# First full raw-Bass version of a fused block: quantised cross product, grouped-query attention with rotary embedding, and int8 FFN with LoRA, hand-synchronised over five engines

A Trainium2 kernel in raw Bass, reviewed for correctness before it was run.

## The reference

~~~python
import numpy as np
import jax
import jax.numpy as jnp
def _softmax(x, axis=-1):
    return jax.nn.softmax(x, axis=axis)
def _gelu(x):
    return jax.nn.gelu(x, approximate=True)
def _silu(x):
    return jax.nn.silu(x)
def _sigmoid(x):
    return jax.nn.sigmoid(x)
def _layernorm(x, axis=-1, eps=1e-05):
    m = jnp.mean(x, axis=axis, keepdims=True)
    v = jnp.var(x, axis=axis, keepdims=True)
    return (x - m) / jnp.sqrt(v + eps)
def _scatter_add(tgt, idx, src, axis=0):
    return tgt.at[idx].add(src)
def _segment_sum(src, seg, n):
    return jax.ops.segment_sum(src, seg, n)
kernel_name = 'mk_perceiver_d1_seqx_r4_d215ec'
def setup_inputs(seed: int=0):
    np.random.seed(seed)
    _w = jnp.asarray
    def _rec_inputs():
        import jax
        import jax.numpy as jnp
        _rk = jax.random.key(seed)
        x = -0.000125 + 0.9999 * jax.random.normal(jax.random.fold_in(_rk, 1), (2, 64, 1024), jnp.float32)
        _lenS = 64 - jax.random.randint(jax.random.fold_in(_rk, 7), (2,), 0, max(1, 64 // 4) + 1, jnp.int32)
        _lenS2 = 1024 - jax.random.randint(jax.random.fold_in(_rk, 8), (2,), 0, max(1, 1024 // 4) + 1, jnp.int32)
        _ctx_4096P = jax.random.normal(jax.random.fold_in(_rk, 11), (2, 16, 1024), jnp.float32)
        _ctx_4096c = jax.random.dirichlet(jax.random.fold_in(_rk, 511), 0.3 * jnp.ones((16,), jnp.float32), (2, 1024))
        _ctx_4096t = jnp.einsum('bsk,bkd->bsd', _ctx_4096c, _ctx_4096P)
        _ctx_4096t = _ctx_4096t * jax.lax.rsqrt(jnp.mean(jnp.square(_ctx_4096t)) + 1e-12) * 0.953939
        ctx_4096 = -5.72187e-05 + 0.999849 * (_ctx_4096t + 0.3 * jax.random.normal(jax.random.fold_in(_rk, 611), (2, 1024, 1024), jnp.float32))
        return (x, ctx_4096)
    x, ctx_4096 = _rec_inputs()
    def _L0_xattn_setup():
        import jax, jax.numpy as jnp
        import numpy as np
        QMIN = 0.0
        QMAX = 255.0
        def fake_quant(x, scale, zp):
            s = scale.reshape(())
            z = zp.reshape(())
            q = jnp.clip(jnp.round(x / s + z), QMIN, QMAX)
            return (q - z) * s
        key = jax.random.key(seed)
        k1, k2 = jax.random.split(key)
        B, M, K, N = (4, 512, 1024, 1024)
        x1 = jax.random.normal(k1, (B, M, K), dtype=jnp.float32)
        x2 = jax.random.normal(k2, (B, K, N), dtype=jnp.float32)
        x1_scale = jnp.full((1,), 8.0 / 255.0, dtype=jnp.float32)
        x1_zp = jnp.full((1,), 128.0, dtype=jnp.float32)
        x2_scale = jnp.full((1,), 8.0 / 255.0, dtype=jnp.float32)
        x2_zp = jnp.full((1,), 128.0, dtype=jnp.float32)
        return {'x1': x1, 'x2': x2, 'x1_scale': x1_scale, 'x1_zp': x1_zp, 'x2_scale': x2_scale, 'x2_zp': x2_zp}
    _L0_xattn_all = _L0_xattn_setup()
    _L0_xattn_in = {k: v for k, v in _L0_xattn_all.items() if k in ('x1_scale', 'x1_zp', 'x2_scale', 'x2_zp')}
    del _L0_xattn_all
    def _L0_attn_setup():
        import math
        import jax, jax.numpy as jnp
        import numpy as np
        B, T, E = (2, 512, 1024)
        H, HKV = (32, 8)
        DH = E // H
        G = H // HKV
        ROPE_THETA = 500000.0
        ROPE_FACTOR = 32.0
        HI_FREQ_FACTOR = 4.0
        LO_FREQ_FACTOR = 1.0
        ORIG_CTX = 2048
        def _rope_cos_sin(t_len):
            inv_freq = 1.0 / ROPE_THETA ** (jnp.arange(0, DH, 2, dtype=jnp.float32) / DH)
            wavelen = 2.0 * math.pi / inv_freq
            cut_lo = ORIG_CTX / HI_FREQ_FACTOR
            cut_hi = ORIG_CTX / LO_FREQ_FACTOR
            inv_freq = jnp.where(wavelen > cut_hi, inv_freq / ROPE_FACTOR, inv_freq)
            smooth = (ORIG_CTX / wavelen - LO_FREQ_FACTOR) / (HI_FREQ_FACTOR - LO_FREQ_FACTOR)
            smoothed = (1.0 - smooth) * inv_freq / ROPE_FACTOR + smooth * inv_freq
            is_medium = ~(wavelen < cut_hi) & ~(wavelen > cut_lo)
            inv_freq = jnp.where(is_medium, smoothed, inv_freq)
            pos = jnp.arange(t_len, dtype=jnp.float32)
            freqs = pos[:, None] * inv_freq[None, :]
            emb = jnp.concatenate([freqs, freqs], axis=-1)
            return (jnp.cos(emb), jnp.sin(emb))
        def _rotate_half(x):
            x1, x2 = jnp.split(x, 2, axis=-1)
            return jnp.concatenate([-x2, x1], axis=-1)
        key = jax.random.key(seed)
        kx, kq, kk, kv, ko = jax.random.split(key, 5)
        w = lambda k, shape: jax.random.normal(k, shape, jnp.float32) * 0.02
        return {'x': jax.random.normal(kx, (B, T, E), jnp.float32), 'Wq': w(kq, (E, E)), 'Wk': w(kk, (HKV * DH, E)), 'Wv': w(kv, (HKV * DH, E)), 'Wo': w(ko, (E, E))}
    _L0_attn_all = _L0_attn_setup()
    _L0_attn_in = {k: v for k, v in _L0_attn_all.items() if k in ('Wq', 'Wk', 'Wv', 'Wo')}
    del _L0_attn_all
    def _L0_ffn_setup():
        import jax, jax.numpy as jnp
        import numpy as np
        LORA_ALPHA = 32.0
        LORA_R = 16
        SCALING = LORA_ALPHA / LORA_R
        key = jax.random.key(seed)
        k1, k2, k3, k4, k5, k6 = jax.random.split(key, 6)
        B, S, D_IN, D_OUT = (4, 512, 1024, 1024)
        x = jax.random.normal(k1, (B, S, D_IN), dtype=jnp.float32)
        qweight = jax.random.randint(k2, (D_OUT, D_IN), -127, 128, dtype=jnp.int32).astype(jnp.int8)
        scales = jax.random.uniform(k3, (D_OUT,), dtype=jnp.float32, minval=0.5, maxval=1.5) * 0.01
        bias = jax.random.normal(k4, (D_OUT,), dtype=jnp.float32) * 0.02
        bound = 1.0 / np.sqrt(D_IN)
        lora_A = jax.random.uniform(k5, (LORA_R, D_IN), dtype=jnp.float32, minval=-bound, maxval=bound)
        lora_B = jax.random.normal(k6, (D_OUT, LORA_R), dtype=jnp.float32) * 0.01
        return {'x': x, 'qweight': qweight, 'scales': scales, 'bias': bias, 'lora_A': lora_A, 'lora_B': lora_B}
    _L0_ffn_all = _L0_ffn_setup()
    _L0_ffn_in = {k: v for k, v in _L0_ffn_all.items() if k in ('qweight', 'scales', 'bias', 'lora_A', 'lora_B')}
    del _L0_ffn_all
    return {'x': x, 'ctx_4096': ctx_4096, 'L0_xattn_x1_scale': _L0_xattn_in['x1_scale'], 'L0_xattn_x1_zp': _L0_xattn_in['x1_zp'], 'L0_xattn_x2_scale': _L0_xattn_in['x2_scale'], 'L0_xattn_x2_zp': _L0_xattn_in['x2_zp'], 'L0_attn_Wq': _L0_attn_in['Wq'], 'L0_attn_Wk': _L0_attn_in['Wk'], 'L0_attn_Wv': _L0_attn_in['Wv'], 'L0_attn_Wo': _L0_attn_in['Wo'], 'L0_ffn_qweight': _L0_ffn_in['qweight'], 'L0_ffn_scales': _L0_ffn_in['scales'], 'L0_ffn_bias': _L0_ffn_in['bias'], 'L0_ffn_lora_A': _L0_ffn_in['lora_A'], 'L0_ffn_lora_B': _L0_ffn_in['lora_B']}
def reference(x, ctx_4096, L0_xattn_x1_scale, L0_xattn_x1_zp, L0_xattn_x2_scale, L0_xattn_x2_zp, L0_attn_Wq, L0_attn_Wk, L0_attn_Wv, L0_attn_Wo, L0_ffn_qweight, L0_ffn_scales, L0_ffn_bias, L0_ffn_lora_A, L0_ffn_lora_B):
    import jax
    import jax.numpy as jnp
    def _L0_xattn_ref(x1, x2, x1_scale, x1_zp, x2_scale, x2_zp):
        import jax, jax.numpy as jnp
        import numpy as np
        QMIN = 0.0
        QMAX = 255.0
        def fake_quant(x, scale, zp):
            s = scale.reshape(())
            z = zp.reshape(())
            q = jnp.clip(jnp.round(x / s + z), QMIN, QMAX)
            return (q - z) * s
        q1 = fake_quant(x1, x1_scale, x1_zp)
        q2 = fake_quant(x2, x2_scale, x2_zp)
        return jnp.matmul(q1, q2)
    def _L0_attn_ref(x, Wq, Wk, Wv, Wo):
        import math
        import jax, jax.numpy as jnp
        import numpy as np
        B, T, E = (2, 512, 1024)
        H, HKV = (32, 8)
        DH = E // H
        G = H // HKV
        ROPE_THETA = 500000.0
        ROPE_FACTOR = 32.0
        HI_FREQ_FACTOR = 4.0
        LO_FREQ_FACTOR = 1.0
        ORIG_CTX = 2048
        def _rope_cos_sin(t_len):
            inv_freq = 1.0 / ROPE_THETA ** (jnp.arange(0, DH, 2, dtype=jnp.float32) / DH)
            wavelen = 2.0 * math.pi / inv_freq
            cut_lo = ORIG_CTX / HI_FREQ_FACTOR
            cut_hi = ORIG_CTX / LO_FREQ_FACTOR
            inv_freq = jnp.where(wavelen > cut_hi, inv_freq / ROPE_FACTOR, inv_freq)
            smooth = (ORIG_CTX / wavelen - LO_FREQ_FACTOR) / (HI_FREQ_FACTOR - LO_FREQ_FACTOR)
            smoothed = (1.0 - smooth) * inv_freq / ROPE_FACTOR + smooth * inv_freq
            is_medium = ~(wavelen < cut_hi) & ~(wavelen > cut_lo)
            inv_freq = jnp.where(is_medium, smoothed, inv_freq)
            pos = jnp.arange(t_len, dtype=jnp.float32)
            freqs = pos[:, None] * inv_freq[None, :]
            emb = jnp.concatenate([freqs, freqs], axis=-1)
            return (jnp.cos(emb), jnp.sin(emb))
        def _rotate_half(x):
            x1, x2 = jnp.split(x, 2, axis=-1)
            return jnp.concatenate([-x2, x1], axis=-1)
        b, t, _ = x.shape
        q = (x @ Wq.T).reshape(b, t, H, DH).transpose(0, 2, 1, 3)
        k = (x @ Wk.T).reshape(b, t, HKV, DH).transpose(0, 2, 1, 3)
        v = (x @ Wv.T).reshape(b, t, HKV, DH).transpose(0, 2, 1, 3)
        cos, sin = _rope_cos_sin(t)
        cos = cos.astype(x.dtype)[None, None]
        sin = sin.astype(x.dtype)[None, None]
        q = q * cos + _rotate_half(q) * sin
        k = k * cos + _rotate_half(k) * sin
        qg = q.reshape(b, HKV, G, t, DH)
        scores = jnp.einsum('bhgtd,bhkd->bhgtk', qg.astype(jnp.float32), k.astype(jnp.float32)) / math.sqrt(DH)
        causal = jnp.tril(jnp.ones((t, t), dtype=bool))
        scores = jnp.where(causal[None, None, None], scores, jnp.finfo(jnp.float32).min)
        attn = jax.nn.softmax(scores, axis=-1).astype(x.dtype)
        ctx = jnp.einsum('bhgtk,bhkd->bhgtd', attn, v)
        out = ctx.reshape(b, H, t, DH).transpose(0, 2, 1, 3).reshape(b, t, E)
        return out @ Wo.T
    def _L0_ffn_ref(x, qweight, scales, bias, lora_A, lora_B):
        import jax, jax.numpy as jnp
        import numpy as np
        LORA_ALPHA = 32.0
        LORA_R = 16
        SCALING = LORA_ALPHA / LORA_R
        w = qweight.astype(x.dtype) * scales[:, None]
        base = jnp.einsum('bsi,oi->bso', x, w) + bias
        lora = jnp.einsum('bsr,or->bso', jnp.einsum('bsi,ri->bsr', x, lora_A), lora_B)
        return base + lora * SCALING
    x = x + _L0_xattn_ref(_layernorm(x, axis=-1), ctx_4096, L0_xattn_x1_scale, L0_xattn_x1_zp, L0_xattn_x2_scale, L0_xattn_x2_zp)
    x = x + _L0_attn_ref(_layernorm(x, axis=-1), L0_attn_Wq, L0_attn_Wk, L0_attn_Wv, L0_attn_Wo)
    x = x + _L0_ffn_ref(_layernorm(x, axis=-1), L0_ffn_qweight, L0_ffn_scales, L0_ffn_bias, L0_ffn_lora_A, L0_ffn_lora_B)
    return x
_drawn_inputs = setup_inputs
def setup_inputs(seed=0):
    import zlib
    import numpy as np
    out = dict(_drawn_inputs(seed))
    spreads = {}
    factors = {'L0_attn_Wq': 8.0,
     'L0_attn_Wk': 8.0,
     'L0_attn_Wv': 8.0,
     'L0_attn_Wo': 8.0,
     'L0_ffn_bias': 64.0,
     'L0_ffn_lora_A': 8.0,
     'L0_ffn_lora_B': 8.0}
    for name, (base, spread) in spreads.items():
        noise = np.random.default_rng([zlib.crc32(name.encode()), seed]).standard_normal(out[name].shape)
        drawn = base * np.exp(spread * noise) if base else spread * noise
        out[name] = jnp.asarray(drawn.astype(out[name].dtype))
    for name, factor in factors.items():
        out[name] = (out[name] * factor).astype(out[name].dtype)
    return out
~~~

## The kernel

A first version; none has passed the check yet.

The kernel computes all three residual sub-blocks in one launch, holding the 128 tokens on the partitions and all activations in SBUF. The quantised product runs as exact bf16 integers, with the zero-point terms taken from a row sum and from ones packed into the unused half of the stationary operand. Attention packs heads into 32-row tiles, adds the causal mask by an identity matmul and shares the PSUM evacuations between ScalarE and VectorE. The FFN splits the normalised input into three bf16 parts against exact int8 weights, and LoRA and bias go through one 17-row matmul.

~~~python
from contextlib import ExitStack
import concourse.bass as bass
from concourse import mybir
P = 128
B, T, E = 2, 64, 1024
KT = E // P
HALF = 512
HKV, DH = 8, 32
A, R = 2, 4
G = 4
LORA_R = 16
LORA_SCALE = 2.0
EPS = 1e-5
QSHIFT = 128.0
UNITS = B * KT
CHUNK = 2
F32 = mybir.dt.float32
BF16 = mybir.dt.bfloat16
U8 = mybir.dt.uint8
I8 = mybir.dt.int8
ALU = mybir.AluOpType
ACT = mybir.ActivationFunctionType
AX = mybir.AxisListType
C_ID, C_COS, C_SIN, C_MASK = 0, P, P + DH, P + 2 * DH
C_ALL = P + 2 * DH + T
S1, S2, Z1, Z2 = range(4)
def build(nc, x, ctx_in, params, consts, wkvT, wqT, woT, qwT, aT, bT, bias, scales, out):
    with ExitStack() as es:
        def sb(name, shape, dt):
            return es.enter_context(nc.sbuf_tensor(name, shape, dt))
        def sem(name):
            return es.enter_context(nc.semaphore(name))
        bank = [es.enter_context(nc.psum_tensor(f"bank{i}", [P, HALF], F32)) for i in range(8)]
        raw = sb("raw", [P, UNITS * E], F32)
        ctx_u8 = sb("ctx_u8", [P, UNITS, E], U8)
        ctxq = sb("ctxq", [P, UNITS * E], BF16)
        wq = sb("wq", [P, KT, E], F32)
        wkv = sb("wkv", [P, KT, HALF], F32)
        cst = sb("cst", [P, C_ALL], F32)
        par = sb("par", [P, 4], F32)
        sc = sb("sc", [P, 8], F32)
        xs = sb("xs", [P, E], F32)
        x0r = sb("x0r", [P, E], F32)
        xcor = sb("xcor", [P, E], F32)
        x1 = sb("x1", [P, E], F32)
        x2 = sb("x2", [P, E], F32)
        nrm = sb("nrm", [P, E], F32)
        nT = sb("nT", [P, KT, P], F32)
        y_u8 = sb("y_u8", [P, E], U8)
        q1 = sb("q1", [P, E], BF16)
        q1T = sb("q1T", [P, KT, B, P], BF16)
        identb = sb("identb", [P, P], BF16)
        maskb = sb("maskb", [P, G * A, T], BF16)
        stats = sb("stats", [P, 3, 2, 6], F32)
        mv = sb("mv", [P, 3, 2], F32)
        rs = sb("rs", [P, 3, 5], F32)
        rowsum = sb("rowsum", [P, 2], F32)
        warm = sb("warm", [P, 1], F32)
        kr = sb("kr", [P, A * R * DH], F32)
        v_tok = sb("v_tok", [P, A * R * DH], F32)
        v2 = sb("v2", [P, B, R * DH], F32)
        kT = sb("kT", [P, A, P], F32)
        rmax = sb("rmax", [P, R, 8], F32)
        rsum = sb("rsum", [P, R, 8], F32)
        rinv = sb("rinv", [P, R, 8], F32)
        lora = sb("lora", [32, P], F32)
        bTb = sb("bTb", [LORA_R + 1, E], F32)
        aTs = sb("aTs", [P, KT, LORA_R], F32)
        wo = raw[:, 0:8 * E].rearrange("p (k n) -> p k n", k=KT)
        late = raw[:, 8 * E:16 * E]
        qw8 = late[:, 0:2 * E].bitcast(I8).rearrange("p (k n) -> p k n", k=KT)
        qwb = late[:, 2 * E:6 * E].bitcast(BF16).rearrange("p (k n) -> p k n", k=KT)
        scl = late[:, 6 * E:7 * E]
        outs = late[:, 7 * E:8 * E]
        att = ctxq[:, :].bitcast(F32)
        sS = att[:, 0:2048].rearrange("p (r c t) -> p r c t", r=R, c=8)
        eS = att[:, 2048:4096].rearrange("p (r c t) -> p r c t", r=R, c=8)
        pT = att[:, 4096:6144].rearrange("p (r i t) -> p r i t", r=R, i=G)
        qr = att[:, 6144:7168]
        rot = att[:, 7168:8192]
        tail = ctx_u8[:, :, :].rearrange("p u n -> p (u n)")
        qT = tail[:, 0:4 * E].bitcast(F32).rearrange("p (k t) -> p k t", k=KT)
        cT = tail[:, 4 * E:8 * E].bitcast(F32).rearrange("p (k t) -> p k t", k=KT)
        n_hi, n_mid, n_lo = (tail[:, (8 + 2 * j) * E:(10 + 2 * j) * E].bitcast(BF16)
                             .rearrange("p (k t) -> p k t", k=KT) for j in range(3))
        n_res = qT
        ident = cst[:, C_ID:C_ID + P]
        cos = cst[:, C_COS:C_COS + DH]
        sin = cst[:, C_SIN:C_SIN + DH]
        XT = [bank[0], bank[1]]
        XA = [[bank[2], bank[3]], [bank[4], bank[5]]]
        KV, QP = bank[6], [bank[7], bank[2]]
        KTP, QTP = bank[3], [bank[0], bank[1]]
        SCO = [bank[4], bank[5], bank[6], bank[3]]
        PTP = [bank[0], bank[1], bank[7], bank[2]]
        CTP = [bank[4], bank[5]]
        WOP = [bank[6], bank[3]]
        FFP = [bank[7], bank[2]]
        LDP = bank[4]
        LUP = [bank[5], bank[6]]
        s_par, s_cst, s_x = sem("s_par"), sem("s_cst"), sem("s_x")
        NCH = UNITS // CHUNK
        s_ctx = [sem(f"s_ctx{c}") for c in range(NCH)]
        s_wkv = [sem(f"s_wkv{c}") for c in range(2)]
        s_wq = [sem(f"s_wq{c}") for c in range(4)]
        s_wo = [sem(f"s_wo{c}") for c in range(4)]
        s_qw, s_scl, s_aT, s_bT, s_bias = (sem(n) for n in ("s_qw", "s_scl", "s_aT", "s_bT", "s_bias"))
        s_vdup, s_out = sem("s_vdup"), sem("s_out")
        s_warm = sem("warm_ready")
        s_sc = sem("scalars_step")
        s_idb = sem("bf16_constants_ready")
        s_ones = sem("ones_ready")
        s_lora1 = sem("lora_ones_ready")
        s_bn = sem("bn_stats_done")
        s_mv = sem("mean_var_ready")
        s_sd = sem("deviation_ready")
        s_nw = sem("newton_step")
        s_n = sem("normed_ready")
        s_y = sem("q1_rounded")
        s_q1 = sem("q1_ready")
        s_row = sem("rowconst_step")
        s_x0r = sem("x0r_ready")
        s_q1t = sem("q1_transposed")
        s_q1T = sem("q1T_ready")
        s_u8 = sem("ctx_rounded")
        s_cq = sem("ctxq_ready")
        s_xa = sem("cross_done")
        s_cor = sem("xcor_ready")
        s_x1a = sem("x1_partial")
        s_x1 = sem("x1_ready")
        s_nt = sem("norm_transposed")
        s_nT = sem("nT_ready")
        s_kv = sem("kv_done")
        s_v = sem("v_ready")
        s_kq = sem("rotation_products")
        s_rk = sem("rotated")
        s_q = sem("q_done")
        s_tt = sem("kq_transposed")
        s_T = sem("kqT_ready")
        s_s = sem("scores_done")
        s_max = sem("rowmax_ready")
        s_sub = sem("scores_shifted")
        s_exp = sem("exp_ready")
        s_sum = sem("rowsum_ready")
        s_inv = sem("rowinv_ready")
        s_p = sem("probs_ready")
        s_pt = sem("probs_transposed")
        s_pT = sem("pT_ready")
        s_c = sem("context_done")
        s_cT = sem("cT_ready")
        s_o = sem("wo_done")
        s_x2 = sem("x2_ready")
        s_qwb = sem("qwb_ready")
        s_hi, s_res, s_mid, s_lo = (sem(n) for n in ("n_hi_ready", "n_res_ready", "n_mid_ready", "n_lo_ready"))
        s_ld, s_ldc, s_lu = sem("lora_down_done"), sem("lora_ready"), sem("lora_up_done")
        s_xl, s_ff, s_t, s_fin = sem("x2_plus_lora"), sem("ffn_done"), sem("scaled_ready"), sem("final_ready")
        block = es.enter_context(nc.Block())
        def unit(u):
            c, j = divmod(u, CHUNK)
            return c % B, (c // B) * CHUNK + j
        @block.sync
        def _(sp):
            sp.dma_start(xs[:, :], x).then_inc(s_x, 16)
            for c in range(NCH):
                b, k = unit(c * CHUNK)
                src = ctx_in[b].rearrange("(k p) n -> p k n", p=P)[:, k:k + CHUNK, :]
                dst = raw[:, c * CHUNK * E:(c + 1) * CHUNK * E].rearrange("p (k n) -> p k n", k=CHUNK)
                sp.dma_start(dst, src).then_inc(s_ctx[c], 16)
            wkv_v = wkvT.rearrange("(k p) n -> p k n", p=P)
            for c in range(2):
                sp.dma_start(wkv[:, 4 * c:4 * c + 4, :], wkv_v[:, 4 * c:4 * c + 4, :]).then_inc(s_wkv[c], 16)
            wq_v = wqT.rearrange("(k p) n -> p k n", p=P)
            for c in range(4):
                h, kk = divmod(c, 2)
                ks, ns = slice(4 * kk, 4 * kk + 4), slice(h * HALF, (h + 1) * HALF)
                sp.dma_start(wq[:, ks, ns], wq_v[:, ks, ns]).then_inc(s_wq[c], 16)
            wo_v = woT.rearrange("(k p) n -> p k n", p=P)
            sp.wait_ge(s_u8, 8)
            for c in range(4):
                sp.dma_start(wo[:, 2 * c:2 * c + 2, :], wo_v[:, 2 * c:2 * c + 2, :]).then_inc(s_wo[c], 16)
            sp.wait_ge(s_u8, UNITS)
            sp.dma_start(qw8, qwT.rearrange("(k p) n -> p k n", p=P)).then_inc(s_qw, 16)
            sp.dma_start(scl, scales.partition_broadcast(P)).then_inc(s_scl, 16)
            sp.dma_start(bTb[0:LORA_R, :], bT).then_inc(s_bT, 16)
            sp.dma_start(bTb[LORA_R:LORA_R + 1, :], bias).then_inc(s_bias, 16)
            sp.dma_start(aTs[:, :, :], aT.rearrange("(k p) n -> p k n", p=P)).then_inc(s_aT, 16)
            for h in range(2):
                sp.wait_ge(s_fin, h + 1)
                sp.dma_start(out[:, h * HALF:(h + 1) * HALF], outs[:, h * HALF:(h + 1) * HALF]).then_inc(s_out, 16)
            sp.wait_ge(s_out, 32)
        @block.scalar
        def _(act):
            act.dma_start(par[:, :], params).then_inc(s_par, 16)
            act.dma_start(cst[:, :], consts).then_inc(s_cst, 16)
            def deviation(i):
                act.wait_ge(s_mv, 2 * i + 2)
                nc.scalar.activation(rs[:, i, 1:2], rs[:, i, 0:1], ACT.Sqrt).then_inc(s_sd, 1)
            act.wait_ge(s_warm, 1)
            nc.scalar.activation(warm[:, :], warm[:, :], ACT.Sqrt).then_inc(s_warm, 1)
            deviation(0)
            act.wait_ge(s_y, 1)
            nc.scalar.activation(q1[:, :], y_u8[:, :], ACT.Copy, bias=-QSHIFT,
                                 accum_out=rowsum[:, 0:1]).then_inc(s_q1, 1)
            act.wait_ge(s_ones, 1)
            act.wait_ge(s_q1t, 1)
            q1p = XT[0][:, :].bitcast(BF16).rearrange("p (k b t) -> p k b t", k=KT, b=B)
            for b in range(B):
                nc.scalar.activation(q1T[:, :, b, b * T:(b + 1) * T], q1p[:, :, b, :], ACT.Copy).then_inc(s_q1T, 1)
            for u in range(UNITS):
                act.wait_ge(s_u8, u + 1)
                nc.scalar.activation(ctxq[:, u * E:(u + 1) * E], ctx_u8[:, u, :], ACT.Copy,
                                     bias=-QSHIFT).then_inc(s_cq, 1)
            act.wait_ge(s_xa, 1)
            for h in range(2):
                cols = slice(h * HALF, (h + 1) * HALF)
                for b in range(B):
                    mine = slice(b * T, (b + 1) * T)
                    other = slice((1 - b) * T, (2 - b) * T)
                    nc.scalar.activation(xcor[mine, cols], XA[b][h][other, :], ACT.Copy,
                                         scale=sc[mine, 5:6]).then_inc(s_cor, 1)
            deviation(1)
            nc.scalar.activation(warm[:, :], warm[:, :], ACT.Exp).then_inc(s_warm, 1)
            def take_nT(i, h):
                act.wait_ge(s_nt, 2 * (i - 1) + h + 1)
                nc.scalar.activation(nT[:, 4 * h:4 * h + 4, :], XT[h][:, :], ACT.Copy).then_inc(s_nT, 1)
            take_nT(1, 0)
            take_nT(1, 1)
            act.wait_ge(s_kv, 1)
            nc.scalar.activation(v_tok[:, :], KV[:, 256:512], ACT.Copy).then_inc(s_v, 1)
            act.wait_ge(s_v, 1)
            for b in range(B):
                for a in range(A):
                    act.dma_start(v2[a * T:(a + 1) * T, b, :],
                                  v_tok[b * T:(b + 1) * T, a * P:(a + 1) * P]).then_inc(s_vdup, 16)
            act.wait_ge(s_tt, 1)
            nc.scalar.activation(kT[:, :, :], KTP[:, 0:256], ACT.Copy).then_inc(s_T, 1)
            for h in range(2):
                act.wait_ge(s_tt, h + 2)
                nc.scalar.activation(qT[:, 4 * h:4 * h + 4, :], QTP[h][:, :], ACT.Copy).then_inc(s_T, 1)
            for r in range(R):
                act.wait_ge(s_sub, r + 1)
                nc.scalar.activation(eS[:, r], sS[:, r], ACT.Exp, scale=float(DH) ** -0.5).then_inc(s_exp, 1)
                if r >= 1:
                    act.wait_ge(s_pt, r)
                    nc.scalar.activation(pT[:, r - 1], PTP[r - 1][:, :], ACT.Copy).then_inc(s_pT, 1)
            act.wait_ge(s_pt, R)
            nc.scalar.activation(pT[:, R - 1], PTP[R - 1][:, :], ACT.Copy).then_inc(s_pT, 1)
            nc.scalar.activation(warm[:, :], warm[:, :], ACT.Sqrt).then_inc(s_warm, 1)
            act.wait_ge(s_c, 1)
            nc.scalar.activation(cT[:, 0:4, :], CTP[0][:, :], ACT.Copy).then_inc(s_cT, 1)
            deviation(2)
            for h in range(2):
                ks = slice(4 * h, 4 * h + 4)
                act.wait_ge(s_nt, 2 + h + 1)
                nc.scalar.activation(n_hi[:, ks, :], XT[h][:, :], ACT.Copy).then_inc(s_hi, 1)
            for h in range(2):
                ks = slice(4 * h, 4 * h + 4)
                act.wait_ge(s_res, h + 1)
                nc.scalar.activation(n_mid[:, ks, :], n_res[:, ks, :], ACT.Copy).then_inc(s_mid, 1)
            take_nT(2, 0)
            take_nT(2, 1)
            act.wait_ge(s_lora1, 1)
            act.wait_ge(s_ld, 1)
            nc.scalar.activation(lora[0:LORA_R, :], LDP[0:LORA_R, 0:P], ACT.Copy, scale=LORA_SCALE).then_inc(s_ldc, 1)
        @block.gpsimd
        def _(pool):
            nc.gpsimd.memset(q1T[:, :, 0, T:P], 1.0)
            nc.gpsimd.memset(q1T[:, :, 1, 0:T], 1.0).then_inc(s_ones, 1)
            nc.gpsimd.memset(lora[:, :], 1.0).then_inc(s_lora1, 1)
            pool.wait_ge(s_row, 2)
            nc.gpsimd.tensor_scalar(x0r[:, :], xs[:, :], rowsum[:, 1:2], 0.0, ALU.add, ALU.add).then_inc(s_x0r, 1)
            pool.wait_ge(s_qw, 16)
            for k in range(KT):
                nc.gpsimd.tensor_copy(qwb[:, k, :], qw8[:, k, :]).then_inc(s_qwb, 1)
        @block.vector
        def _(dve):
            nc.vector.memset(warm[:, :], 1.0).then_inc(s_warm, 1)
            dve.wait_ge(s_par, 16)
            nc.vector.reciprocal(sc[:, 0:2], par[:, S1:S2 + 1])
            nc.vector.tensor_tensor(sc[:, 2:3], par[:, S1:S1 + 1], par[:, S2:S2 + 1], ALU.mult)
            nc.vector.tensor_scalar(sc[:, 3:5], par[:, Z1:Z2 + 1], -QSHIFT, None, ALU.add).then_inc(s_sc, 1)
            dve.wait_ge(s_sc, 1)
            nc.vector.tensor_scalar(sc[:, 5:7], sc[:, 3:5], sc[:, 2:3], -1.0, ALU.mult, ALU.mult).then_inc(s_sc, 1)
            dve.wait_ge(s_sc, 2)
            nc.vector.tensor_scalar(sc[:, 7:8], sc[:, 6:7], sc[:, 3:4], -float(E), ALU.mult, ALU.mult).then_inc(s_sc, 1)
            dve.wait_ge(s_cst, 16)
            nc.vector.tensor_copy(identb[:, :], ident)
            nc.vector.tensor_copy(maskb[:, :, :], cst[:, C_MASK:C_MASK + T].unsqueeze(1).to_broadcast([P, 8, T]))\
                .then_inc(s_idb, 1)
            def stats_half(i, src, h):
                nc.vector.bn_stats(stats[:, i, h, :], src[:, h * HALF:(h + 1) * HALF]).then_inc(s_bn, 1)
            def recip_root(i):
                dve.wait_ge(s_bn, 2 * i + 2)
                nc.vector.bn_aggr(mv[:, i, :], stats[:, i].rearrange("p a b -> p (a b)")).then_inc(s_mv, 1)
                dve.wait_ge(s_mv, 2 * i + 1)
                nc.vector.tensor_scalar(rs[:, i, 0:1], mv[:, i, 1:2], EPS, None, ALU.add).then_inc(s_mv, 1)
                dve.wait_ge(s_sd, i + 1)
                nc.vector.reciprocal(rs[:, i, 2:3], rs[:, i, 1:2]).then_inc(s_nw, 1)
                dve.wait_ge(s_nw, 4 * i + 1)
                nc.vector.scalar_tensor_tensor(out=rs[:, i, 3:4], in0=rs[:, i, 2:3], scalar=rs[:, i, 0:1],
                                               in1=rs[:, i, 2:3], op0=ALU.mult, op1=ALU.mult).then_inc(s_nw, 1)
                dve.wait_ge(s_nw, 4 * i + 2)
                nc.vector.tensor_scalar(rs[:, i, 3:4], rs[:, i, 3:4], -0.5, 1.5, ALU.mult, ALU.add).then_inc(s_nw, 1)
                dve.wait_ge(s_nw, 4 * i + 3)
                nc.vector.tensor_tensor(rs[:, i, 4:5], rs[:, i, 3:4], rs[:, i, 2:3], ALU.mult).then_inc(s_nw, 1)
                dve.wait_ge(s_nw, 4 * i + 4)
            def normed(i, src, cols):
                nc.vector.tensor_scalar(nrm[:, cols], src[:, cols], mv[:, i, 0:1], rs[:, i, 4:5],
                                        ALU.subtract, ALU.mult).then_inc(s_n, 1)
            dve.wait_ge(s_x, 16)
            stats_half(0, xs, 0)
            stats_half(0, xs, 1)
            recip_root(0)
            normed(0, xs, slice(0, E))
            dve.wait_ge(s_sc, 3)
            dve.wait_ge(s_n, 1)
            nc.vector.tensor_scalar(y_u8[:, :], nrm[:, :], sc[:, 0:1], par[:, Z1:Z1 + 1],
                                    ALU.mult, ALU.add).then_inc(s_y, 1)
            for u in range(UNITS):
                dve.wait_ge(s_ctx[u // CHUNK], 16)
                nc.vector.tensor_scalar(ctx_u8[:, u, :], raw[:, u * E:(u + 1) * E], sc[:, 1:2], par[:, Z2:Z2 + 1],
                                        ALU.mult, ALU.add).then_inc(s_u8, 1)
                if u == 4:
                    dve.wait_ge(s_q1, 1)
                    nc.vector.tensor_scalar(rowsum[:, 1:2], rowsum[:, 0:1], sc[:, 6:7], sc[:, 7:8],
                                            ALU.mult, ALU.add).then_inc(s_row, 2)
            dve.wait_ge(s_xa, 1)
            dve.wait_ge(s_x0r, 1)
            for h in range(2):
                cols = slice(h * HALF, (h + 1) * HALF)
                for b in range(B):
                    mine = slice(b * T, (b + 1) * T)
                    nc.vector.scalar_tensor_tensor(out=x1[mine, cols], in0=XA[b][h][mine, :], scalar=sc[mine, 2:3],
                                                   in1=x0r[mine, cols], op0=ALU.mult, op1=ALU.add).then_inc(s_x1a, 1)
            for h in range(2):
                cols = slice(h * HALF, (h + 1) * HALF)
                dve.wait_ge(s_x1a, 2 * h + 2)
                dve.wait_ge(s_cor, 2 * h + 2)
                nc.vector.tensor_tensor(x1[:, cols], x1[:, cols], xcor[:, cols], ALU.add).then_inc(s_x1, 1)
            for h in range(2):
                dve.wait_ge(s_x1, h + 1)
                stats_half(1, x1, h)
            recip_root(1)
            normed(1, x1, slice(0, HALF))
            normed(1, x1, slice(HALF, E))
            def rotate(n, src, dst, tmp, heads):
                s4 = src.rearrange("p (h d) -> p h d", d=DH)
                d3 = dst.rearrange("p (h d) -> p h d", d=DH)
                t3 = tmp.rearrange("p (h d) -> p h d", d=DH)
                hd = DH // 2
                nc.vector.tensor_tensor(d3, s4, cos.unsqueeze(1).to_broadcast([P, heads, DH]), ALU.mult)
                nc.vector.tensor_tensor(t3[:, :, 0:hd], s4[:, :, hd:DH],
                                        sin[:, 0:hd].unsqueeze(1).to_broadcast([P, heads, hd]), ALU.mult)
                nc.vector.tensor_tensor(t3[:, :, hd:DH], s4[:, :, 0:hd],
                                        sin[:, hd:DH].unsqueeze(1).to_broadcast([P, heads, hd]),
                                        ALU.mult).then_inc(s_kq, 1)
                dve.wait_ge(s_kq, n + 1)
                nc.vector.tensor_tensor(dst, dst, tmp, ALU.add).then_inc(s_rk, 1)
            dve.wait_ge(s_kv, 1)
            rotate(0, KV[:, 0:256], kr[:, :], rot[:, 0:256], 8)
            for h in range(2):
                cols = slice(h * HALF, (h + 1) * HALF)
                dve.wait_ge(s_q, h + 1)
                if h == 0:
                    dve.wait_ge(s_rk, 1)
                rotate(h + 1, QP[h][:, :], qr[:, cols], rot[:, cols], 16)
            def shifted(r):
                dve.wait_ge(s_s, r + 1)
                s3 = SCO[r][:, :].rearrange("p (c t) -> p c t", t=T)
                nc.vector.tensor_reduce(rmax[:, r, :], s3, AX.X, ALU.max).then_inc(s_max, 1)
                dve.wait_ge(s_max, r + 1)
                nc.vector.tensor_tensor(sS[:, r], s3, rmax[:, r, :].unsqueeze(2).to_broadcast([P, 8, T]),
                                        ALU.subtract).then_inc(s_sub, 1)
            def probs(r):
                dve.wait_ge(s_exp, r + 1)
                nc.vector.tensor_reduce(rsum[:, r, :], eS[:, r], AX.X, ALU.add).then_inc(s_sum, 1)
                dve.wait_ge(s_sum, r + 1)
                nc.vector.reciprocal(rinv[:, r, :], rsum[:, r, :]).then_inc(s_inv, 1)
                dve.wait_ge(s_inv, r + 1)
                nc.vector.tensor_tensor(eS[:, r], eS[:, r], rinv[:, r, :].unsqueeze(2).to_broadcast([P, 8, T]),
                                        ALU.mult).then_inc(s_p, 1)
            for r in range(R):
                shifted(r)
                if r >= 1:
                    probs(r - 1)
            probs(R - 1)
            dve.wait_ge(s_c, 2)
            nc.vector.tensor_copy(cT[:, 4:8, :], CTP[1][:, :]).then_inc(s_cT, 1)
            for h in range(2):
                cols = slice(h * HALF, (h + 1) * HALF)
                dve.wait_ge(s_o, h + 1)
                nc.vector.tensor_tensor(x2[:, cols], WOP[h][:, :], x1[:, cols], ALU.add).then_inc(s_x2, 1)
                dve.wait_ge(s_x2, h + 1)
                stats_half(2, x2, h)
            recip_root(2)
            normed(2, x2, slice(0, HALF))
            normed(2, x2, slice(HALF, E))
            for h in range(2):
                ks = slice(4 * h, 4 * h + 4)
                dve.wait_ge(s_hi, h + 1)
                nc.vector.tensor_tensor(n_res[:, ks, :], XT[h][:, :].rearrange("p (k t) -> p k t", k=4),
                                        n_hi[:, ks, :], ALU.subtract).then_inc(s_res, 1)
            for h in range(2):
                ks = slice(4 * h, 4 * h + 4)
                dve.wait_ge(s_mid, h + 1)
                nc.vector.tensor_tensor(n_lo[:, ks, :], n_res[:, ks, :], n_mid[:, ks, :],
                                        ALU.subtract).then_inc(s_lo, 1)
            for h in range(2):
                cols = slice(h * HALF, (h + 1) * HALF)
                dve.wait_ge(s_lu, h + 1)
                nc.vector.tensor_tensor(x2[:, cols], LUP[h][:, :], x2[:, cols], ALU.add).then_inc(s_xl, 1)
            dve.wait_ge(s_scl, 16)
            for h in range(2):
                cols = slice(h * HALF, (h + 1) * HALF)
                dve.wait_ge(s_ff, h + 1)
                nc.vector.tensor_tensor(outs[:, cols], FFP[h][:, :], scl[:, cols], ALU.mult).then_inc(s_t, 1)
                dve.wait_ge(s_t, h + 1)
                dve.wait_ge(s_xl, h + 1)
                nc.vector.tensor_tensor(outs[:, cols], outs[:, cols], x2[:, cols], ALU.add).then_inc(s_fin, 1)
        @block.tensor
        def _(pe):
            pe.wait_ge(s_idb, 1)
            pe.wait_ge(s_q1, 1)
            q1p = XT[0][:, :].bitcast(BF16)
            for k in range(KT):
                last = nc.tensor.transpose(q1p[:, k * P:(k + 1) * P], q1[:, k * P:(k + 1) * P], identb[:, :])
            last.then_inc(s_q1t, 1)
            pe.wait_ge(s_q1T, 2)
            for u in range(UNITS):
                b, k = unit(u)
                pe.wait_ge(s_cq, u + 1)
                for h in range(2):
                    last = nc.tensor.matmul(XA[b][h][:, :], q1T[:, k, b, :],
                                            ctxq[:, u * E + h * HALF:u * E + (h + 1) * HALF],
                                            start=(k == 0), stop=(k == KT - 1))
            last.then_inc(s_xa, 1)
            def transpose_norm(i):
                for h in range(2):
                    pe.wait_ge(s_n, 1 + 2 * (i - 1) + h + 1)
                    if h == 0:
                        pe.wait_ge(s_cst, 16)
                    for j in range(4):
                        k = 4 * h + j
                        last = nc.tensor.transpose(XT[h][:, j * P:(j + 1) * P], nrm[:, k * P:(k + 1) * P], ident)
                    last.then_inc(s_nt, 1)
            transpose_norm(1)
            for k in range(KT):
                if k % 4 == 0:
                    pe.wait_ge(s_nT, k // 4 + 1)
                    pe.wait_ge(s_wkv[k // 4], 16)
                last = nc.tensor.matmul(KV[:, :], nT[:, k, :], wkv[:, k, :], start=(k == 0), stop=(k == KT - 1))
            last.then_inc(s_kv, 1)
            def queries(h):
                for k in range(KT):
                    if k % 4 == 0:
                        pe.wait_ge(s_wq[2 * h + k // 4], 16)
                    last = nc.tensor.matmul(QP[h][:, :], nT[:, k, :], wq[:, k, h * HALF:(h + 1) * HALF],
                                            start=(k == 0), stop=(k == KT - 1))
                last.then_inc(s_q, 1)
            queries(0)
            pe.wait_ge(s_rk, 1)
            for a in range(A):
                last = nc.tensor.transpose(KTP[:, a * P:(a + 1) * P], kr[:, a * P:(a + 1) * P], ident)
            last.then_inc(s_tt, 1)
            queries(1)
            def transpose_queries(h):
                pe.wait_ge(s_rk, h + 2)
                for j in range(4):
                    last = nc.tensor.transpose(QTP[h][:, j * P:(j + 1) * P],
                                               qr[:, (4 * h + j) * P:(4 * h + j + 1) * P], ident)
                last.then_inc(s_tt, 1)
            transpose_queries(0)
            for r in range(R):
                if r == 2:
                    pe.wait_ge(s_v, 1)
                if r == 3:
                    pe.wait_ge(s_T, 1)
                nc.tensor.matmul(SCO[r][:, :], identb[:, :], maskb[:, :, :].rearrange("p c t -> p (c t)"),
                                 start=True, stop=False, skip_group_check=True)
            transpose_queries(1)
            for r in range(R):
                rows = slice(r * DH, (r + 1) * DH)
                pe.wait_ge(s_T, 3)
                for a in range(A):
                    for i in range(G):
                        for b in range(B):
                            toks = slice(b * T, (b + 1) * T)
                            c = 2 * i + a
                            last = nc.tensor.matmul(SCO[r][toks, c * T:(c + 1) * T], qT[rows, 4 * a + i, toks],
                                                    kT[rows, a, toks], start=False, stop=True,
                                                    skip_group_check=True)
                last.then_inc(s_s, 1)
            def transpose_probs(r):
                pe.wait_ge(s_p, r + 1)
                e2 = eS[:, r].rearrange("p (i a) t -> p i (a t)", a=A)
                for i in range(G):
                    last = nc.tensor.transpose(PTP[r][:, i * P:(i + 1) * P], e2[:, i, :], ident)
                last.then_inc(s_pt, 1)
            def context(r):
                pe.wait_ge(s_pT, r + 1)
                if r == 0:
                    pe.wait_ge(s_vdup, 16 * A * B)
                    pe.wait_ge(s_sub, 2)
                for a in range(A):
                    for b in range(B):
                        rows = slice(a * T, (a + 1) * T)
                        dst = CTP[a][r * DH:(r + 1) * DH, :].rearrange("p (i t) -> p i t", i=G)
                        last = nc.tensor.matmul(dst[:, :, b * T:(b + 1) * T], v2[rows, b, r * DH:(r + 1) * DH],
                                                pT[rows, r, :, b * T:(b + 1) * T],
                                                start=(b == 0), stop=True, skip_group_check=True)
                    if r == R - 1:
                        last.then_inc(s_c, 1)
            for r in range(R):
                transpose_probs(r)
                if r >= 1:
                    context(r - 1)
            context(R - 1)
            pe.wait_ge(s_sub, R)
            for h in range(2):
                for k in range(KT):
                    if h == 0 and k % 4 == 0:
                        pe.wait_ge(s_cT, k // 4 + 1)
                    if h == 0 and k % 2 == 0:
                        pe.wait_ge(s_wo[k // 2], 16)
                    last = nc.tensor.matmul(WOP[h][:, :], cT[:, k, :], wo[:, k, h * HALF:(h + 1) * HALF],
                                            start=(k == 0), stop=(k == KT - 1))
                last.then_inc(s_o, 1)
            transpose_norm(2)
            def part(n, src, ready):
                for h in range(2):
                    for k in range(KT):
                        if h == 0 and k % 4 == 0:
                            pe.wait_ge(ready, k // 4 + 1)
                        if n == 0 and h == 0:
                            pe.wait_ge(s_qwb, k + 1)
                        last = nc.tensor.matmul(FFP[h][:, :], src[:, k, :], qwb[:, k, h * HALF:(h + 1) * HALF],
                                                start=(n == 0 and k == 0), stop=(n == 2 and k == KT - 1),
                                                skip_group_check=True)
                    if n == 2:
                        last.then_inc(s_ff, 1)
            part(0, n_hi, s_hi)
            part(1, n_mid, s_mid)
            pe.wait_ge(s_aT, 16)
            for k in range(KT):
                if k % 4 == 0:
                    pe.wait_ge(s_nT, 2 + k // 4 + 1)
                last = nc.tensor.matmul(LDP[0:LORA_R, 0:P], aTs[:, k, :], nT[:, k, :],
                                        start=(k == 0), stop=(k == KT - 1))
            last.then_inc(s_ld, 1)
            pe.wait_ge(s_bT, 16)
            pe.wait_ge(s_bias, 16)
            pe.wait_ge(s_ldc, 1)
            for h in range(2):
                nc.tensor.matmul(LUP[h][:, :], lora[0:LORA_R + 1, :], bTb[:, h * HALF:(h + 1) * HALF],
                                 start=True, stop=True).then_inc(s_lu, 1)
            part(2, n_lo, s_lo)
def _rope_tables(np):
    f = np.float32
    inv = (f(1.0) / f(500000.0) ** (np.arange(0, DH, 2, dtype=f) / f(DH))).astype(f)
    wavelen = f(2.0 * np.pi) / inv
    ctx_len, hi, lo, factor = 2048, 4.0, 1.0, 32.0
    base = np.where(wavelen > ctx_len / lo, inv / f(factor), inv).astype(f)
    smooth = (f(ctx_len) / wavelen - f(lo)) / f(hi - lo)
    smoothed = (f(1.0) - smooth) * base / f(factor) + smooth * base
    medium = ~(wavelen < ctx_len / hi) & ~(wavelen > ctx_len / lo)
    inv = np.where(medium, smoothed, base).astype(f)
    ang = np.arange(T, dtype=f)[:, None] * inv[None, :]
    c, s = np.cos(ang).astype(f), np.sin(ang).astype(f)
    return np.concatenate([c, c], 1), np.concatenate([-s, s], 1)
def kernel(**inputs):
    import numpy as _np
    import concourse.bacc as _bacc
    from concourse import mybir as _mybir
    from concourse.bass_utils import run_bass_kernel_spmd as _run
    f = _np.float32
    cos, sin = _rope_tables(_np)
    mask = _np.where(_np.tril(_np.ones((T, T), bool)), f(0), f(-1e30)).astype(f)
    consts = _np.concatenate([_np.eye(P, dtype=f)] + [_np.tile(t, (B, 1)) for t in (cos, sin, mask)], 1)
    def rows(n):
        return _np.asarray(inputs[n])
    params = _np.stack([_np.broadcast_to(rows("L0_xattn_" + n).reshape(1), (P,))
                        for n in ("x1_scale", "x2_scale", "x1_zp", "x2_zp")], 1)
    perm = _np.arange(E).reshape(A, R, G, DH).transpose(0, 2, 1, 3).reshape(-1)
    arrays = {
        "x": rows("x").reshape(P, E),
        "ctx": rows("ctx_4096"),
        "params": params,
        "consts": consts,
        "wkvT": _np.concatenate([rows("L0_attn_Wk"), rows("L0_attn_Wv")], 0).T,
        "wqT": rows("L0_attn_Wq")[perm].T,
        "woT": rows("L0_attn_Wo").T[perm],
        "qwT": rows("L0_ffn_qweight").T,
        "aT": rows("L0_ffn_lora_A").T,
        "bT": rows("L0_ffn_lora_B").T,
        "bias": rows("L0_ffn_bias").reshape(1, E),
        "scales": rows("L0_ffn_scales").reshape(E),
    }
    arrays = {k + "_dram": _np.ascontiguousarray(v) for k, v in arrays.items()}
    nc = _bacc.Bacc("TRN2", target_bir_lowering=False, num_devices=1)
    args = [nc.dram_tensor(k, v.shape, _mybir.dt.from_np(v.dtype), kind="ExternalInput").ap()
            for k, v in arrays.items()]
    out = nc.dram_tensor("out_dram", (P, E), F32, kind="ExternalOutput").ap()
    build(nc, *args, out)
    r = _run(nc, [arrays], core_ids=[0])
    return r.results[0]["out_dram"].reshape(B, T, E)
~~~

## The check

The check is the build for the chip, then a run in the instruction-level simulator with its race detector on. The run must end, and the outputs must be finite and agree with the reference within bounds. The ways it can end:

A. it passes
B. a data race: two accesses to the same memory (SBUF, PSUM or DRAM) that nothing orders, a PSUM bank conflict among them
C. a semaphore race: a wait that different increments can meet, or an increment or clear that is not ordered with a wait and can change what the wait sees
D. deadlock or hang: instructions wait on each other for ever, whether the build finds the cycle, the simulator stops, or the run times out
E. NaN or inf turns up in an output or on the way
F. wrong values: finite, but they differ from the reference by more than the check allows
G. a read of memory that was never written or still holds another tile's data, or an access out of bounds
H. the build refuses the kernel: no space, an operand or instruction that the hardware rules do not allow, or a check of the builder such as low-precision accumulation
I. the chip stops the program with an error

## The review, before the run

**Semaphores.** Most have one incrementing engine, and the counts match:
- `s_bn` 2 per norm, `s_mv` 2, `s_nw` 4, `s_n` 1+2+2, `s_nt` 4, `s_nT` 4, `s_T` 3, `s_tt` 3.
- `s_vdup` is waited for only at its total of 64, and `s_out` at 32. Each context and weight chunk has its own semaphore.
- `s_warm` has two writers, but ScalarE increments it only after waiting for VectorE's 1.

`s_cT` is different. ScalarE runs `activation(cT[:, 0:4, :], CTP[0]...).then_inc(s_cT, 1)` after `s_c >= 1`. VectorE runs `tensor_copy(cT[:, 4:8, :], CTP[1]...).then_inc(s_cT, 1)` after `s_c >= 2`. Nothing orders the two copies.

TensorE waits `pe.wait_ge(s_cT, k // 4 + 1)`, so at k=0 it waits for 1 and takes that to mean that chunks 0..3 are ready. VectorE's increment satisfies that wait equally well. TensorE would then read `cT[:, 0:4]` while it still holds `ctx_u8` bytes or is being written.

The order is plausibly reversed in practice. The two `s_c` increments are only two small matmuls apart. ScalarE first runs the `warm` Sqrt, a table-set switch after Exp, which the Trainium skill's ScalarE page puts at microseconds. VectorE is free once `probs(3)` is done. Neither `s_sub >= R` nor `s_wo` covers ScalarE's copy. The wait for 2 at k=4 is sound but comes too late for k=0..3.

**PSUM banks.** Reuse is ordered:
- Mask matmuls on bank 6 wait `s_v` (and `s_rk` earlier); on bank 3 they wait `s_T >= 1`.
- `CTP` over `SCO[0..1]` waits `s_sub >= 2`; `WOP` waits `s_sub >= R`.
- `PTP` follows `s_T >= 3`; `FFP` follows the `pT` copies.

In `context`, b=0 with `start=True` clears quadrant r, and b=1 overwrites disjoint columns, which is correct. Score row tiles use one bank per r, and context row tiles one bank per a.

The second doubt is `KV`. After `s_kv`, ScalarE reads `KV[:, 256:512]` while VectorE reads `KV[:, 0:256]`: same bank, same quadrants, unordered. The Trainium skill's PSUM page counts concurrent reads by two engines as a collision. If the race detector models that, it reports B earlier. The `XA` reads use opposite partition halves, so their quadrants are disjoint. The `XT` reads in the FFN split are serialised through `s_hi` and `s_res`.

**SBUF aliases.** `wo` and `late` reload `raw` after `s_u8` 8 and 16. `att` over `ctxq` follows `s_xa`. `qT`, `cT` and `n_*` over `ctx_u8` follow the unit conversions. `rot` reuse waits `s_rk >= 1`. `n_res` over `qT` is ordered through `s_nt` and `s_hi`. All safe.

**Same-engine read after write.** VectorE waits on its own semaphore, or on a chain through ScalarE, at each dependent step. `warm` is ordered through the `s_q1`/`s_q1t` and `s_nT`/`s_kv` chains.

**Space.** The tensors sum to about 207 KiB per partition against about 208 usable. That is tight but fits.

**Initialisation.** `q1T` halves, `lora` row 16, all 17 used rows of `bTb` and all of `v2` are written before they are read.

**Layout.** `perm` gives (a, g, r, d), matching chunk `4a+i` in `qT`, `cT` and `wo`. Score column block `c = 2i+a` matches the `e2` rearrangement. The sin table carries the sign.

**Numerics.** Integers up to 128 are exact in bf16, the max is subtracted before Exp, and masked scores give zero. A few rounding ties may flip because of the reciprocal multiply.

**Deadlock.** The Exp/`pT`/`probs` interleave and the mask waits unwind without a cycle.

**Build.** 2-D inputs against 3-D outputs in copies, tiles at partition 96 and `then_inc(s_row, 2)` are the unverified forms.

Least trust: the `s_cT >= 1` wait.

A 4%, B 27%, C 50%, D 2%, E 1%, F 5%, G 2%, H 8%, I 1%
Forecast: C.

## The result

The version failed with a data race.

~~~text
PsumBankConflict: PSUM bank conflict (core 0): Activation READ(bank6) and the earlier DVE READ(bank6) both use PSUM bank 6, partitions 0-31, and nothing orders them: the earlier instruction is DVE instruction #54 and engine Activation is only synchronized with DVE instructions through #51. Two engines may not access one 2048-byte PSUM bank within the same 32-partition quadrant at the same time, reads included and whether or not their bytes overlap (here partitions 0-127 on DVE and 0-127 on Activation): the bank is one single-ported RAM per partition and the hardware does not arbitrate. On trn2 the NEFF runs to completion and NRT reports TRAINIUM_NC_ERROR_TYPE_PSUM_COLLISION (NRT_EXEC_COMPLETED_WITH_ERR, code 1004), a colliding read can return corrupted data and a colliding Activation or DVE write is mostly dropped; measured for every pairing of a PE write, an Activation read or write and a DVE read or write in one block, clean across quadrants and across banks. Order the two with a semaphore wait, or put them on different banks. (neuron-cc's scheduler fences such pairs, in a pass concourse does not run; Tile serializes the accesses to each PSUM bank.)
Prior Instruction I-308 : DVE TensorTensor out=[dt.float32@ctxq_set+7184:[[8192, 128], [32, 8], [1, 16]]] in=[dt.float32@bank6_set:[[512, 128], [32, 8], [1, 16]], dt.float32@cst_set+176:[[256, 128], [0, 8], [1, 16]]] op=AluOpType.mult  update:S[rotation_products]++1
Current Instruction I-142 : ACT Activation wait:S[kv_done]>=1 out=[dt.float32@v_tok_set:[[256, 128], [1, 256]]] in=[dt.float32@bank6_set+256:[[512, 128], [1, 256]], 0, 1, 0] func=ActivationFunctionType.Copy  update:S[v_ready]++1
~~~

## The repair

A later version passed the same check. Against the failing version:

~~~diff
--- before.py
+++ after.py
@@ -68,6 +68,7 @@
         aTs = sb("aTs", [P, KT, LORA_R], F32)
         wo = raw[:, 0:8 * E].rearrange("p (k n) -> p k n", k=KT)
         late = raw[:, 8 * E:16 * E]
+        qw_words = late[:, 0:2 * E].bitcast(mybir.dt.int32).rearrange("p (k n) -> p k n", k=KT)
         qw8 = late[:, 0:2 * E].bitcast(I8).rearrange("p (k n) -> p k n", k=KT)
         qwb = late[:, 2 * E:6 * E].bitcast(BF16).rearrange("p (k n) -> p k n", k=KT)
         scl = late[:, 6 * E:7 * E]
@@ -147,7 +148,7 @@
         s_pt = sem("probs_transposed")
         s_pT = sem("pT_ready")
         s_c = sem("context_done")
-        s_cT = sem("cT_ready")
+        s_cT = [sem("cT0_ready"), sem("cT1_ready")]
         s_o = sem("wo_done")
         s_x2 = sem("x2_ready")
         s_qwb = sem("qwb_ready")
@@ -179,7 +180,7 @@
             for c in range(4):
                 sp.dma_start(wo[:, 2 * c:2 * c + 2, :], wo_v[:, 2 * c:2 * c + 2, :]).then_inc(s_wo[c], 16)
             sp.wait_ge(s_u8, UNITS)
-            sp.dma_start(qw8, qwT.rearrange("(k p) n -> p k n", p=P)).then_inc(s_qw, 16)
+            sp.dma_start(qw_words, qwT.rearrange("(k p) n -> p k n", p=P)).then_inc(s_qw, 16)
             sp.dma_start(scl, scales.partition_broadcast(P)).then_inc(s_scl, 16)
             sp.dma_start(bTb[0:LORA_R, :], bT).then_inc(s_bT, 16)
             sp.dma_start(bTb[LORA_R:LORA_R + 1, :], bias).then_inc(s_bias, 16)
@@ -226,6 +227,7 @@
             take_nT(1, 0)
             take_nT(1, 1)
             act.wait_ge(s_kv, 1)
+            act.wait_ge(s_kq, 1)
             nc.scalar.activation(v_tok[:, :], KV[:, 256:512], ACT.Copy).then_inc(s_v, 1)
             act.wait_ge(s_v, 1)
             for b in range(B):
@@ -247,7 +249,7 @@
             nc.scalar.activation(pT[:, R - 1], PTP[R - 1][:, :], ACT.Copy).then_inc(s_pT, 1)
             nc.scalar.activation(warm[:, :], warm[:, :], ACT.Sqrt).then_inc(s_warm, 1)
             act.wait_ge(s_c, 1)
-            nc.scalar.activation(cT[:, 0:4, :], CTP[0][:, :], ACT.Copy).then_inc(s_cT, 1)
+            nc.scalar.activation(cT[:, 0:4, :], CTP[0][:, :], ACT.Copy).then_inc(s_cT[0], 1)
             deviation(2)
             for h in range(2):
                 ks = slice(4 * h, 4 * h + 4)
@@ -385,7 +387,7 @@
                     probs(r - 1)
             probs(R - 1)
             dve.wait_ge(s_c, 2)
-            nc.vector.tensor_copy(cT[:, 4:8, :], CTP[1][:, :]).then_inc(s_cT, 1)
+            nc.vector.tensor_copy(cT[:, 4:8, :], CTP[1][:, :]).then_inc(s_cT[1], 1)
             for h in range(2):
                 cols = slice(h * HALF, (h + 1) * HALF)
                 dve.wait_ge(s_o, h + 1)
@@ -519,7 +521,7 @@
             for h in range(2):
                 for k in range(KT):
                     if h == 0 and k % 4 == 0:
-                        pe.wait_ge(s_cT, k // 4 + 1)
+                        pe.wait_ge(s_cT[k // 4], 1)
                     if h == 0 and k % 2 == 0:
                         pe.wait_ge(s_wo[k // 2], 16)
                     last = nc.tensor.matmul(WOP[h][:, :], cT[:, k, :], wo[:, k, h * HALF:(h + 1) * HALF],
@@ -559,10 +561,11 @@
     inv = (f(1.0) / f(500000.0) ** (np.arange(0, DH, 2, dtype=f) / f(DH))).astype(f)
     wavelen = f(2.0 * np.pi) / inv
     ctx_len, hi, lo, factor = 2048, 4.0, 1.0, 32.0
-    base = np.where(wavelen > ctx_len / lo, inv / f(factor), inv).astype(f)
+    cut_lo, cut_hi = ctx_len / hi, ctx_len / lo
+    base = np.where(wavelen > cut_hi, inv / f(factor), inv).astype(f)
     smooth = (f(ctx_len) / wavelen - f(lo)) / f(hi - lo)
     smoothed = (f(1.0) - smooth) * base / f(factor) + smooth * base
-    medium = ~(wavelen < ctx_len / hi) & ~(wavelen > ctx_len / lo)
+    medium = ~(wavelen < cut_hi) & ~(wavelen > cut_lo)
     inv = np.where(medium, smoothed, base).astype(f)
     ang = np.arange(T, dtype=f)[:, None] * inv[None, :]
     c, s = np.cos(ang).astype(f), np.sin(ang).astype(f)
@@ -589,7 +592,7 @@
         "wkvT": _np.concatenate([rows("L0_attn_Wk"), rows("L0_attn_Wv")], 0).T,
         "wqT": rows("L0_attn_Wq")[perm].T,
         "woT": rows("L0_attn_Wo").T[perm],
-        "qwT": rows("L0_ffn_qweight").T,
+        "qwT": _np.ascontiguousarray(rows("L0_ffn_qweight").T).view(_np.int32),
         "aT": rows("L0_ffn_lora_A").T,
         "bT": rows("L0_ffn_lora_B").T,
         "bias": rows("L0_ffn_bias").reshape(1, E),
~~~

## Which parts matter

Each of these was run through the same check:

- only the part of the repair at lines 71 to 71 (from `qw8 = late[:, 0:2 * E].bitcast(I8).rearrange("p (k n) -> p k n", k=KT)`) of the failing version: failed with a data race, as before
- only the part of the repair at lines 229 to 229 (from `nc.scalar.activation(v_tok[:, :], KV[:, 256:512], ACT.Copy).then_inc(s`) of the failing version: failed with a semaphore race ("SemaphoreRace: PE (I-648) waits for semaphore $169 cT_ready >= 1, which can be met by DVE (I-366) (incremented it to 1) and also by Activation (I-173) (incremented it to 2): on hardware the wait may pass after either.")
- only the part of the repair at lines 562 to 592 (from `base = np.where(wavelen > ctx_len / lo, inv / f(factor), inv).astype(f`) of the failing version: was refused by the build ("AssertionError: in_.size() = 262144, out.size() = 1048576 in_.shape = (128, 8, 256), out.shape = (128, 8, 1024) /   line 604, in kernel: build(nc, *args, out) /   line 161, in build: @block.sync")
- the repair without its part at lines 150 to 182 (from `s_cT = sem("cT_ready")`) of the failing version: was refused by the build ("AssertionError: in_.size() = 262144, out.size() = 1048576 in_.shape = (128, 8, 256), out.shape = (128, 8, 1024) /   line 606, in kernel: build(nc, *args, out) /   line 162, in build: @block.sync")
- the repair without its part at lines 229 to 229 (from `nc.scalar.activation(v_tok[:, :], KV[:, 256:512], ACT.Copy).then_inc(s`) of the failing version: failed with a data race, as before
- the repair without its part at lines 562 to 592 (from `base = np.where(wavelen > ctx_len / lo, inv / f(factor), inv).astype(f`) of the failing version: was refused by the build ("AssertionError: in_.size() = 1048576, out.size() = 262144 in_.shape = (128, 8, 1024), out.shape = (128, 8, 256) /   line 605, in kernel: build(nc, *args, out) /   line 162, in build: @block.sync")

## Why

The K and V projections share one PSUM bank: `KV, QP = bank[6], [bank[7], bank[2]]`. TensorE finishes the projection with `last.then_inc(s_kv, 1)`, and that one increment releases two readers.

ScalarE runs `act.wait_ge(s_kv, 1)` and then `nc.scalar.activation(v_tok[:, :], KV[:, 256:512], ACT.Copy)`. VectorE runs `dve.wait_ge(s_kv, 1)` and then `rotate(0, KV[:, 0:256], kr[:, :], rot[:, 0:256], 8)`. The columns are disjoint, but the bank is the same and both use all 128 partitions. No wait stands between them.

The message can be matched by counting. VectorE's compute instructions up to `normed(1, x1, slice(HALF, E))` number 51: 8 for constants, 2+6+1 for the first norm, 1 for `y_u8`, 17 in the unit loop, 4+2 for `x1`, and 2+6+2 for the second norm. ScalarE knows of #51 through `s_n`, TensorE and `s_kv`.

The three products of `rotate(0)` are #52 to #54, and all three read bank 6. #54 is the third: its output offset 7184 is `rot` at 7168 plus 16, its `cst` offset 176 is `C_SIN` (160) plus 16, and it updates `rotation_products`. Nothing tells ScalarE about #52 to #54, hence "only synchronized with DVE instructions through #51".

The line that removes this is `act.wait_ge(s_kq, 1)` before the V copy. `s_kq` rises only on the third product of each `rotate`, so its first increment can come only from `rotate(0)`. The fourth instruction of `rotate` reads `dst` and `tmp` in SBUF, so VectorE's reading of `KV` is then over. No cycle arises, because `rotate(0)` needs only `s_kv`. This is a real ordering and not a way round the checker. The repair without it failed with the data race as before. With that line alone, the data race no longer comes first.

That line alone still does not pass. The run then stops at a semaphore race: `pe.wait_ge(s_cT, k // 4 + 1)` at k=0 waits for 1. ScalarE increments `s_cT` after copying `cT[:, 0:4, :]`, VectorE after copying `cT[:, 4:8, :]`, and nothing orders the two. Either can satisfy the wait, so TensorE may read the first half before ScalarE has written it. The list `s_cT = [sem("cT0_ready"), sem("cT1_ready")]`, with a wait on `s_cT[k // 4]`, gives each half its own signal and cures this second, independent fault.

The rest has nothing to do with either race. `cut_lo` and `cut_hi` are 512 and 2048, but the `medium` test changes with them. The failing version took 512 <= `wavelen` <= 2048 as medium. The repair, like the reference, asks for at least 2048 and at most 512 together, which nothing meets. So the failing version smoothed two of the 16 frequencies (wavelengths of about 862 and 1957) that the reference leaves alone: a third fault, of values. It shares a part of the repair with the host view of `qwT`, and no run shows whether it alone exceeds the check's bounds. `qw_words` and the int32 view of `qwT` move the same bytes of int8 weights as words. Adding only the `qw_words` alias left the data race in place.

The evidence does not settle whether the int32 transfer was needed. Its pieces lie in three parts of the repair, and each run that split the host view from the DMA was refused for unequal sizes (262144 against 1048576). The int8 form did get through the build. What that version would do with only the two race repairs is not run. The refused run without lines 150 to 182 also says nothing about `s_cT`.

## On a chip

Yes. The tool message and the Trainium skill's page "PSUM — Partial Sum Buffer" both say that a ScalarE read and a VectorE read of one bank and quadrant, disjoint columns included, raise a `PSUM_COLLISION` when they overlap: the run ends with status 1004 and the reads can return wrong data, here K or V. One `s_kv` increment releases both readers, so overlap is likely, though no chip run is shown.

## The review in hindsight

The review named the cause and chose another letter. It wrote of `KV`: "same bank, same quadrants, unordered", and quoted the right rule, but hedged with "If the race detector models that, it reports B earlier" and forecast C.

The step that went wrong is that "if". The rule it had just cited covers two reads, and by its own reasoning the `KV` reads come long before the `s_cT` wait. The two reads follow the K/V projection directly; the `cT` copies follow scores, softmax and context. Of two faults it could not close, the earlier one deserved the greater weight.

The `s_cT` finding was correct: with only the `KV` line repaired, the run stopped at that wait with the semaphore race described. The review was also right that the `XA` reads use disjoint quadrants; the repaired version passes with them unchanged. It did miss that the `medium` test in `_rope_tables` differs from the reference's.

## What to carry to other kernels

When one completion semaphore releases two engines, list the PSUM banks each then touches. If they share a bank and a 32-partition quadrant, order them, even when both only read and their columns do not overlap. When two unordered engines increment one semaphore, a wait below the total that either increment can meet does not tell which of them has finished, so give each producer its own. When a reading finds several faults, place them in execution order to predict which shows first.
